# A change to a kernel

A Trainium2 kernel in raw Bass. Each change is traced through the code before it is run; then its result is given, and at the end why.

## The inputs

From the reference program:

~~~python
kernel_name = 'mk_conv_seq_d4_conv_nchw192_r4_7481a6'
~~~

The reference program's inputs, by name, type and shape:

~~~text
x: float32 [16, 48, 16, 16]
L0_conv_en_g: float32 [48]
L0_conv_en_b: float32 [48]
L0_conv_n1_g: float32 [6, 48]
L0_conv_n1_b: float32 [6, 48]
L0_conv_qkv_w: float32 [6, 144, 48]
L0_conv_qkv_b: float32 [6, 144]
L0_conv_proj_w: float32 [6, 48, 48]
L0_conv_proj_b: float32 [6, 48]
L0_conv_rpb: float32 [6, 225, 6]
L0_conv_n2_g: float32 [6, 48]
L0_conv_n2_b: float32 [6, 48]
L0_conv_fc1_w: float32 [6, 192, 48]
L0_conv_fc1_b: float32 [6, 192]
L0_conv_fc2_w: float32 [6, 48, 192]
L0_conv_fc2_b: float32 [6, 48]
L0_conv_fn_g: float32 [48]
L0_conv_fn_b: float32 [48]
L0_conv_conv_w: float32 [48, 48, 3, 3]
L1_conv_norm1_g: float32 [48]
L1_conv_norm1_b: float32 [48]
L1_conv_w_sed: float32 [16, 48, 48]
L1_conv_proj_w: float32 [48, 48]
L1_conv_proj_b: float32 [48]
L1_conv_norm2_g: float32 [48]
L1_conv_norm2_b: float32 [48]
L1_conv_fc1_w: float32 [48, 192]
L1_conv_fc1_b: float32 [192]
L1_conv_fc2_w: float32 [192, 48]
L1_conv_fc2_b: float32 [48]
L2_conv_w1: float32 [12, 48]
L2_conv_gamma: float32 [12]
L2_conv_beta: float32 [12]
L2_conv_running_mean: float32 [12]
L2_conv_running_var: float32 [12]
L2_conv_w2: float32 [432, 12]
L2_conv_b2: float32 [432]
L2_conv_bias: float32 [48]
L3_conv_W_in: float32 [96, 48]
L3_conv_W_dw: float32 [96, 1, 3, 3]
L3_conv_b_dw: float32 [96]
L3_conv_W_xd: float32 [16, 96]
L3_conv_W_w: float32 [1152, 16]
L3_conv_W_l: float32 [384, 16]
L3_conv_W_u: float32 [384, 16]
L3_conv_W_d: float32 [384, 16]
L3_conv_w_m: float32 [4]
L3_conv_grn_gamma: float32 [96]
L3_conv_grn_beta: float32 [96]
L3_conv_ln_w: float32 [96]
L3_conv_ln_b: float32 [96]
L3_conv_W_out: float32 [48, 96]
~~~

## The kernel

This version passes the check below. Parts that the changes do not touch are left out, as marked.

~~~python
import numpy as np
from contextlib import ExitStack
import concourse.bass as bass
from concourse import mybir
from concourse.alu_op_type import AluOpType as ALU
F32 = mybir.dt.float32
BF16 = mybir.dt.bfloat16
ACT = mybir.ActivationFunctionType
AX = mybir.AxisListType
B, C, IMG = 16, 48, 16
HEADS, HD, BLOCKS, MLP = 6, 8, 6, 192
N = 64
# ... lines 13 to 15 left out
FIN_BANK, CONV_BANK, BACK_BANK = (0, 1, 2, 3, 2, 3, 2, 3), (0, 1, 4, 5), (6, 2, 7, 3)
SLOTS = BLOCKS * CHUNKS
TILES = 4
SC = HEADS * N
HP = HEADS // 2
VW = 2 * HD
VO = SC // HD + HEADS
PADW = IMG + 2
# ... lines 24 to 27 left out
WIN = 113
KA = C + 1
# ... lines 30 to 33 left out
V_PROJ, V_PB, V_PCM, V_F1A, V_F1B, V_F2A, V_F2B, V_GA, V_GC, V_FB, V_YB = (int(n) for n in np.cumsum(
# ... lines 35 to 38 left out
Q_XD, Q_OUT, Q_ONE, Q_IND, Q_BDW, Q_LN, Q_GRN, Q_WM, Q_MASK = (int(n) for n in np.cumsum(
# ... lines 40 to 42 left out
U_W1, U_W2, U_BN, U_B2, U_BIAS = (int(n) for n in np.cumsum([0, 64, 4 * 112, 4, 4]))
L2_COLS = U_BIAS + 1
M_MEAN, M_VAR, M_GM, M_OUT, M_ALL = (int(n) for n in np.cumsum([0, 1, 1, 1, 2]))
A_YQ, A_LN, A_GUESS, A_SUM, A_OUT = 0, 3, 4, 5, 11
# ... lines 47 to 52 stand in the diff
    pass
def build(nc, x_tok, wpack, rpb_raw, mask_in, ident_in, ident2_in, en_in, fn_in,
          conv_in, sed_in, sign_in, l1_in, l2_in,
          front_in, taps_in, gates_in, l3_in, spread_in, out):
    with ExitStack() as ctx:
# ... lines 58 to 77 left out
        a2 = sb("a2", [64 + C, 8, PADW, PADW])
# ... lines 79 to 83 left out
        l2w = sb("l2w", [128, L2_COLS])
        neg_half8 = sb("neg_half8", [128, 16])
# ... lines 86 to 89 left out
        ypad = l01("ypad", [64 + C, B, PADW, PADW])
        conv_w = l01("conv_w", [64 + C, 6, 64])
        signs = l01("signs", [128, 288])
        l1w = l01("l1w", [128, L1_COLS])
# ... lines 94 to 107 left out
        for s in range(2):
# ... lines 109 to 122 left out
            t.g1, t.g2 = l0(f"ga{s}", [128, 2, 256]), l0(f"gb{s}", [128, 256])
# ... lines 124 to 130 left out
        g1 = l1("hid1", [128, 2, 3, 512])
        z2, xs2 = l1("z2", [128, 32, 64]), l1("xs2", [128, 4, 512])
# ... lines 133 to 135 left out
        st1 = l1("st1", [128, 4, 4, 8])
        pmean = l1("pmean", [128, 5])
        pooled = l1("pooled", [64 + C, 8])
        t2 = l1("t2", [64, 8])
        wt2 = l1("wt2", [64 + C, 4, 8])
        y2 = l1("y2", [128, 8, 256])
        x2 = l1("x2", [64 + C, 8, IMG, PADW])
        l1("above_sums", [128, 2560])
        a3 = [l1(f"a3{i}", [64 + C, 8, PADW, PADW]) for i in range(2)]
# ... lines 145 to 185 left out
        ld_sed, sed_ready, ld_late, conv_ready, late_set = (sem(n) for n in (
# ... lines 187 to 189 left out
        var_ready, rstd_ready, norm_ready, zT_done, xs_ready, bias_added = (sem(n) for n in (
            "var_ready", "rstd_ready", "norm_ready", "zT_done", "xs_ready", "bias_added"))
        dve_step, sed_done, h_ready, proj1_done, fc1_done, g1_ready, fc2_done, yb_ready, y2_ready = (sem(n) for n in (
            "dve_step", "sed_done", "h_ready", "proj1_done", "fc1_done", "g1_ready", "fc2_done", "yb_ready", "y2_ready"))
        pb_ready, pooled_ready, t_done, t_ready, wt_done, wt_ready, bn_ready, a_begun, a_ready = (sem(n) for n in (
            "pb_ready", "pooled_ready", "t_done", "t_ready", "wt_done", "wt_ready", "bn_ready", "a_begun", "a_ready"))
        ld_gates = sem("ld_gates")
        maps_copied = sems("maps_copied", 2)
# ... lines 198 to 224 left out
        B8 = [t[:, i, :] for t in (*sc_bank, hid_bank, y_bank, z_bank) for i in range(t.shape[1])]
# ... lines 226 to 232 left out
        def _(sp):
# ... lines 234 to 241 left out
            for dst, src in ((ident2[:], ident2_in), (fn_gb[:], fn_in), (perms[:], ident_in[:, 1:3])):
                sp.dma_start(dst, src).then_inc(ld_const, 16)
# ... lines 244 to 252 left out
            for dst, src in ((conv_w[:], conv_in), (l1w[:], l1_in), (l2w[:], l2_in), (front_w[:], front_in),
                             (taps_w[:], taps_in), (l3w[:], l3_in), (spread[:], spread_in)):
                sp.dma_start(dst, src).then_inc(ld_late, 16)
# ... lines 256 to 268 left out
        def _(pool):
# ... lines 270 to 277 left out
            def rstd_e(g):
                lo, hi = EMBED[g]
                pool.wait_ge(emb, 4 * g + 4)
                pool.tensor_tensor(ste[:, 2, TILES * lo:TILES * hi], ste[:, 1, TILES * lo:TILES * hi], neg_half[:, 0:TILES * (hi - lo)],
                                   ALU.pow).then_inc(emb_rstd, 1)
            def set_values():
# ... lines 284 to 286 left out
                for s, t in enumerate(st):
# ... lines 288 to 297 left out
            def rstd_a(n):
                if live(n):
                    pool.wait_ge(var1, n + 1)
                    pool.tensor_tensor(st[n % 2].sta[:, 1], st[n % 2].sta[:, 0], neg_half[:, 0:TILES], ALU.pow).then_inc(rstd1, 1)
            def rstd_b(n):
                if live(n):
                    pool.wait_ge(var2, n + 1)
                    pool.tensor_tensor(st[n % 2].stb[:, 1], st[n % 2].stb[:, 0], neg_half[:, 0:TILES], ALU.pow).then_inc(rstd2, 1)
            def add_b2(n):
                if live(n):
# ... lines 308 to 311 left out
                    b2 = weights(n)[:, W_B2:W_B2 + C].unsqueeze(1).to_broadcast([128, TILES, C])
                    pool.tensor_tensor(x, x, b2, ALU.add).then_inc(b2_added, 1)
            def rstd_f(c):
                pool.wait_ge(varf, c + 1)
                pool.tensor_tensor(stf[:, 1], stf[:, 0], neg_half[:, 0:TILES], ALU.pow).then_inc(rstdf, 1)
# ... lines 317 to 335 left out
            pool.wait_ge(y_dve, CHUNKS)
            pool.wait_ge(ld_late, 16 * 7)
            pool.memset(neg_half8[:], -0.5).then_inc(late_set, 1)
            pool.memset(half8[:], 0.5).then_inc(late_set, 1)
# ... lines 340 to 350 stand in the diff
                pool.wait_ge(norm_ready, e + 1)
                pool.tensor_tensor(chunk(xc1, e), chunk(xc1, e), l1w[:, V_PB:V_PB + C].unsqueeze(1).to_broadcast([128, 8, C]),
                                   ALU.add).then_inc(bias_added, 1)
            bn = [l2w[0:64, U_BN + k:U_BN + k + 1] for k in range(4)]
            for n, op in enumerate((
                    lambda: pool.tensor_scalar(bn[3], bn[3], EPS, None, ALU.add),
                    lambda: pool.tensor_tensor(bn[3], bn[3], neg_half8[0:64, 0:1], ALU.pow),
                    lambda: pool.tensor_tensor(bn[0], bn[0], bn[3], ALU.mult),
                    lambda: pool.tensor_tensor(bn[2], bn[2], bn[0], ALU.mult),
                    lambda: pool.tensor_tensor(bn[1], bn[1], bn[2], ALU.subtract),
                    lambda: pool.tensor_scalar(bn[0], bn[0], 1.0 / 256, None, ALU.mult))):
                if n:
                    pool.wait_ge(bn_ready, n)
# ... lines 364 to 381 stand in the diff
                pool.wait_ge(tail_act[hb], A_SUM + 6)
                pool.tensor_tensor(gxs[hb][:, 1, 0:6], gxs[hb][:, 0, 0:6], half8[:, 0:6], ALU.pow).then_inc(tail_pool[hb], 1)
            def accumulate(dst, src, done):
                pool.dma_start(dst, src, accum_op=ALU.add).then_inc(done, 16)
            def magnitudes(u):
                for k in range(2):
                    for h, (lo, hi) in enumerate(PIECES):
# ... lines 389 to 408 left out
        def _(dve):
# ... lines 410 to 412 left out
            def wide(ap, n):
                return ap.unsqueeze(2).to_broadcast([128, n, C])
# ... lines 415 to 427 left out
            def embed_finish(g):
# ... lines 429 to 434 left out
                dve.tensor_tensor(x, x, en_gb[:, 0].unsqueeze(1).to_broadcast([128, n, C]), ALU.mult).then_inc(emb_done, 1)
                dve.wait_ge(emb_done, 4 * g + 2)
                dve.tensor_tensor(x, x, en_gb[:, 1].unsqueeze(1).to_broadcast([128, n, C]), ALU.add).then_inc(emb_done, 1)
# ... lines 438 to 441 left out
            def centre(b):
# ... lines 443 to 446 left out
                dve.scalar_tensor_tensor(w, wmean[:].unsqueeze(2).to_broadcast([128, 6, C]), -1.0 / C, w,
# ... lines 448 to 462 left out
            def normal_a(n):
# ... lines 464 to 473 left out
                for half in range(2):
                    rows = slice(64 * half, 64 * half + 64)
# ... lines 476 to 481 left out
            def take_k(n):
                if live(n):
# ... lines 484 to 486 left out
                    dve.tensor_tensor(st[n % 2].k[:], hid_bank[0:120, 1, 0:256].unsqueeze(1).to_broadcast([120, 3, 256]),
                                      fn_gb[:, 2:5].unsqueeze(2).to_broadcast([120, 3, 256]), ALU.mult).then_inc(k_ready, 1)
            def take_v(n):
# ... lines 490 to 495 left out
                for b in range(2):
                    src = y_ps[64 * b:64 * b + 64, 0:4 * C].rearrange("p (q h c) -> p q h c", q=4, h=HP)
# ... lines 498 to 520 left out
            def divide(n):
# ... lines 522 to 528 left out
                dve.tensor_tensor(t.on[:, :, 0:C].rearrange("p q (h c) -> p q h c", c=HD),
                                  o[:, :, 0:C].rearrange("p q (h c) -> p q h c", c=HD),
                                  t.rd[:].unsqueeze(3).to_broadcast([128, 4, HEADS, HD]), ALU.mult).then_inc(on_ready, 1)
# ... lines 532 to 589 left out
            def fill(c):
                dve.wait_ge(pe_fin, c + 1)
                src = B8[FIN_BANK[c]][64:64 + C, 0:256].rearrange("p (b y x) -> p b y x", b=2, x=IMG)
                for s in range(2):
                    dst = ypad[64 * s:64 * s + C, 2 * c:2 * c + 2, 9 - s:17 - s, 1:1 + IMG]
# ... lines 595 to 614 left out
            for k in range(SLOTS + 6):
# ... lines 616 to 657 left out
                if 42 <= k < 50:
# ... lines 659 to 662 left out
                    dve.tensor_tensor(sw, sw, signs[:, ks].unsqueeze(2).to_broadcast([128, 36, 16]), ALU.mult).then_inc(sed_ready, 1)
# ... lines 664 to 689 left out
            def b8(ap):
                return ap.unsqueeze(2).to_broadcast([128, 8, C])
            def variance_1(e):
                step(dve.tensor_tensor(chunk(sq1, e), chunk(xc1, e), chunk(xc1, e), ALU.mult))
                step(dve.tensor_reduce(st1[:, e, 1], chunk(sq1, e), AX.X, ALU.add))
                dve.tensor_scalar(st1[:, e, 2], st1[:, e, 1], 1.0 / C, EPS, ALU.mult, ALU.add).then_inc(var_ready, 1)
            def first_norm(e):
                dve.wait_ge(back_done, e + 1)
                tokens = B8[BACK_BANK[e]][:].rearrange("p (t c) -> p t c", c=64)[:, :, 0:C]
                step(dve.tensor_reduce(st1[:, e, 0], tokens, AX.X, ALU.add))
                step(dve.scalar_tensor_tensor(chunk(xc1, e), b8(st1[:, e, 0]), -1.0 / C, tokens, ALU.mult, ALU.add))
                variance_1(e)
            def first_normal(e):
                dve.wait_ge(rstd_ready, e + 1)
                rstd = st1[:, e, 3].rearrange("p (i h) -> p i h", h=2).unsqueeze(3).to_broadcast([128, 4, 2, C])
                dve.tensor_tensor(z1[:, e].rearrange("p h (i c) -> p i h c", c=C), chunk(xc1, e).rearrange("p (i h) c -> p i h c", h=2),
                                  rstd, ALU.mult).then_inc(norm_ready, 1)
            def add_projected(e):
                dve.wait_ge(proj1_done, e + 1)
# ... lines 709 to 716 stand in the diff
                dve.tensor_copy(y2[:, 2 * e:2 * e + 2, :].rearrange("p b k -> p (b k)"), B8[CONV_BANK[e]][:]).then_inc(dve_maps, 1)
            take_map(1)
            for e in range(2):
                first_norm(e)
                first_normal(e)
            w = l1w[:, V_PROJ:V_PCM].rearrange("p (g c) -> p g c", c=C)
            step(dve.tensor_reduce(pmean[:], w, AX.X, ALU.add))
            dve.scalar_tensor_tensor(w, pmean[:].unsqueeze(2).to_broadcast([128, 5, C]), -1.0 / C, w, ALU.mult, ALU.add).then_inc(pb_ready, 1)
            dve.wait_ge(pb_ready, 1)
            step(dve.tensor_scalar(minus[:], ident[:], -1.0, None, ALU.mult))
            step(dve.tensor_tensor(taps_w[:], taps_w[:], front_w[:].unsqueeze(1).to_broadcast([64 + C, 6, DIN]), ALU.mult))
# ... lines 728 to 733 left out
            for g in (4, 5):
                cols = graw[:, g * 4 * DIN:(g + 1) * 4 * DIN].rearrange("p (d c) -> p d c", d=4)
                step(dve.tensor_tensor(cols, cols, l3w[:, Q_WM:Q_WM + 4].unsqueeze(2).to_broadcast([128, 4, DIN]), ALU.mult))
            step(dve.tensor_copy(gpart[0][:], graw[:]))
            step(dve.scalar_tensor_tensor(graw[:], gpart[0][:], l3w[:, Q_MASK:Q_MASK + 1], graw[:], ALU.mult, ALU.add))
            step(dve.tensor_copy(gpart[1][:], graw[:]))
# ... lines 740 to 773 stand in the diff
                dve.tensor_copy(xb[32:64, c, :], B8[PX_BANK[c]][32:64, :]).then_inc(xb_mid, 1)
            def first_magnitudes():
                for g in range(G):
                    cols = slice(512 * g, 512 * (g + 1))
# ... lines 778 to 796 left out
            def unit(u):
# ... lines 798 to 801 left out
                for i in range(6):
# ... lines 803 to 806 left out
                    dst = by_step((xd if d else ysum[hb])[:, 512 * g:512 * (g + 1)]) if i % 2 else states(g)
                    dve.tensor_tensor(dst, by_step(B8[3 + i % 3][:]), seen(hb, d, g), ALU.mult).then_inc(lud_taken, 1)
# ... lines 809 to 814 left out
                if u == 0:
                    dve.wait_ge(late_set, 10)
# ... lines 817 to 909 left out
        def _(act):
            def affine_a(n):
# ... lines 912 to 920 left out
                act.activation(t.xa[0:WIN], y_ps[0:WIN, 0:256], ACT.Identity, scale=w[0:WIN, W_GB:W_GB + 1],
                               bias=w[0:WIN, W_GB + 1:W_GB + 2]).then_inc(xa_ready, 1)
            def affine_b(n):
                if live(n):
# ... lines 925 to 929 left out
                    act.activation(t.xb[0:WIN], y_ps[0:WIN, 0:256], ACT.Identity, scale=w[0:WIN, W_GB + 2:W_GB + 3],
                                   bias=w[0:WIN, W_GB + 3:W_GB + 4]).then_inc(xb_in, 1)
            def take_q(n):
                if live(n):
# ... lines 934 to 936 left out
                    act.activation(st[n % 2].q[:], hid_bank[0:120, 0, 0:256], ACT.Copy, scale=HD ** -0.5).then_inc(q_ready, 1)
# ... lines 938 to 942 left out
            def take_PT(n, u):
                if live(n):
# ... lines 945 to 947 left out
                    act.activation(st[n % 2].pt[:, u::2].rearrange("p v h n -> p v (h n)"), sc_bank[u][:, :, 0:SC],
                                   ACT.Copy).then_inc(pt_ready[u], 1)
            def gelu_a(n):
                if live(n):
# ... lines 952 to 955 left out
                    act.activation(t.g1[:], hid_bank[:, :, 0:256], ACT.Gelu).then_inc(g1_made, 1)
            def gelu_b(n):
                if live(n):
# ... lines 959 to 962 left out
                    act.activation(t.g2[:], z_ps[:, 0:256], ACT.Gelu).then_inc(g2_made, 1)
            def fill(c):
                act.wait_ge(pe_fin, c + 1)
                src = B8[FIN_BANK[c]][0:C, 0:256].rearrange("p (b y x) -> p b y x", b=2, x=IMG)
                for s in range(2):
                    dst = ypad[64 * s:64 * s + C, 2 * c:2 * c + 2, 1 - s:9 - s, 1:1 + IMG]
                    op = act.activation(dst, src, ACT.Identity, scale=fn_gb[0:C, 0:1], bias=fn_gb[0:C, 1:2])
                op.then_inc(y_act, 1)
            def table_high(b):
                cols = slice(T_OFF[b], T_OFF[b] + SC * (1 + b % 2))
                act.wait_ge(ld_rpb[b], 16)
                act.activation(bias_hm[0:64, cols], rpb_sb[:, cols], ACT.Copy).then_inc(hi_done, 1)
            def table_middle(b):
# ... lines 976 to 978 left out
                act.activation(bias_hm[64:128, T_OFF[b]:T_OFF[b] + w], rest, ACT.Copy)
                for u in range(1 + b % 2):
                    op = act.activation(bias_lm[0:64, L_OFF[b] + w * u:L_OFF[b] + w * (u + 1)], rest, ACT.Copy)
# ... lines 982 to 1007 left out
            def take_map(e):
                act.wait_ge(conv_done, e + 1)
                act.activation(y2[:, 2 * e:2 * e + 2, :].rearrange("p b k -> p (b k)"), B8[CONV_BANK[e]][:], ACT.Copy).then_inc(act_maps, 1)
# ... lines 1011 to 1019 left out
            for e in range(4):
                act.wait_ge(zT_done, e + 1)
                for tiles, cols, col in ((slice(0, 4), slice(0, 256), V_GA), (slice(4, 6), slice(256, 384), V_GA + 2)):
                    act.activation(windows(tiles, e), B8[CONV_BANK[e]][:, cols].rearrange("p (y i x) -> p y i x", y=16, x=4), ACT.Identity,
                                   scale=l1w[:, col:col + 1], bias=l1w[:, col + 1:col + 2]).then_inc(xs_ready, 1)
# ... lines 1025 to 1027 left out
            for e in range(4):
                y = y2[0:64 + C, 2 * e:2 * e + 2, :].rearrange("p b k -> p (b k)")
                act.activation(y, y, ACT.Identity, bias=l1w[0:64 + C, V_YB:V_YB + 1]).then_inc(y2_ready, 1)
            by_row = hs[:].rearrange("p j (y i x) -> p j i y x", i=4, x=4)
            for b in range(3):
                act.wait_ge(sed_done, b + 1)
                for part in range(2):
                    if b < 2:
                        rows, dst = (slice(0, 96), by_row[0:96, 0, 2 * b:2 * b + 2]) if part == 0 else (slice(96, 128), by_row[64:96, 1, 2 * b:2 * b + 2])
# ... lines 1037 to 1060 stand in the diff
                    act.wait_ge(gate_done[k], 3 * u + g + 1)
                    if u == 1 and k and g == 0:
                        act.wait_ge(first_added, 6)
                    if u > 1 and k and g % 2 == 0:
                        act.wait_ge(sum_ready[g // 2], 32 * (u - 1))
# ... lines 1066 to 1068 left out
                    else:
                        act.activation(gate[u % 2][:, k, cols], B8[k][:], ACT.Copy).then_inc(gate_taken[k], 1)
            def first_guess(u):
                for h, (lo, hi) in enumerate(PIECES):
# ... lines 1073 to 1078 left out
                    act.activation(guess[:, lo:hi], gsum[u % 2][:, lo:hi], ACT.Ln, bias=gate_eps[:]).then_inc(guess_ready, 1)
                for h, (lo, hi) in enumerate(PIECES):
                    act.wait_ge(guess_ready, 4 * u + h + 1)
                    act.activation(guess[:, lo:hi], guess[:, lo:hi], ACT.Exp, scale=-1.0).then_inc(guess_ready, 1)
            def take_x3(m):
                hb, g = m // 3, m % 3
                act.wait_ge(x3_done, m + 1)
                cols = slice(512 * g, 512 * (g + 1))
                straight = x3[:, hb, cols].rearrange("p (x y b) -> p b y x", y=16, b=2)
                crossed = x3t[:, hb, cols].rearrange("p (y x b) -> p b y x", x=16, b=2)
                for dst in (straight, crossed):
                    act.activation(dst, B8[X3_BANK[m]][:].rearrange("p (b y x) -> p b y x", b=2, x=16), ACT.Identity,
                                   bias=l3w[:, Q_BDW + g:Q_BDW + g + 1]).then_inc(x3_ready, 1)
            def round_px(c):
                act.wait_ge(px_done, c + 1)
                act.activation(xb[:, c, :], B8[PX_BANK[c]][:], ACT.Copy).then_inc(px_hi, 1)
            def middle_px(c):
                act.wait_ge(px_rest, c + 1)
                act.activation(xb[32:64, c, :], B8[PX_BANK[c]][32:64, :], ACT.Copy).then_inc(xb_mid, 1)
            def low_px(c):
                act.wait_ge(px_last, c + 1)
                act.activation(xb[96:128, c, :], B8[PX_BANK[c]][96:128, :], ACT.Copy).then_inc(xb_low, 1)
            def split_px(cs):
                for take in (round_px, middle_px, low_px):
# ... lines 1103 to 1116 stand in the diff
            for g in range(G):
                take_gates(0, g)
            first_guess(0)
            def tail(hb, stages):
# ... lines 1121 to 1126 left out
                if 1 in stages:
                    r = mag[hb][:, 0:512]
                    act.wait_ge(tail_pe[hb], M_VAR + 1)
                    act.activation(r, B8[TAIL_BANK[hb] + 1][:], ACT.Ln, scale=1.0 / DIN, bias=fold[:, 9:10]).then_inc(tail_act[hb], 1)
                    act.wait_ge(tail_act[hb], A_LN + 1)
                    act.activation(r, r, ACT.Exp, scale=-0.5).then_inc(tail_act[hb], 1)
                if 2 in stages:
                    for g in range(G):
                        cols = slice(512 * g, 512 * (g + 1))
                        act.wait_ge(tail_dve[hb], D_YN + g + 1)
                        for b in range(2):
                            j = 2 * g + b
                            act.activation(yc[:, 512 * g + 256 * b:512 * g + 256 * b + 256], yqs[hb][:, cols].rearrange("p (q b) -> p b q", b=2)[:, b],
                                           ACT.Square, scale=l3w[:, Q_LN + g:Q_LN + g + 1], bias=l3w[:, Q_LN + G + g:Q_LN + G + g + 1],
                                           accum_out=gxs[hb][:, 0, j:j + 1]).then_inc(tail_act[hb], 1)
                if 3 in stages:
                    act.wait_ge(tail_dve[hb], D_V2 + 6)
                    for q in range(2):
                        act.wait_ge(tail_pe[hb], M_OUT + q + 1)
                        act.activation(ob[hb][:, q], B8[TAIL_BANK[hb] + q][0:64 + C, :], ACT.Copy).then_inc(tail_act[hb], 1)
            for u in range(1, 8):
# ... lines 1148 to 1153 left out
                if u == 1:
                    take_x3(3)
                    take_x3(4)
                if u == 2:
                    take_x3(5)
# ... lines 1159 to 1165 left out
        def _(pe):
# ... lines 1167 to 1183 left out
            def project_qk(n):
# ... lines 1185 to 1192 left out
                for part, col in enumerate((W_Q, W_K)):
                    op = pe.matmul(hid_bank[0:120, part, 0:256], w[0:WIN, col:col + 120], t.xa[0:WIN, :], start=True, stop=True)
# ... lines 1195 to 1207 left out
            def bias(n, u):
# ... lines 1209 to 1217 left out
                for r in range(2):
                    for part in range(2):
                        if shifted(n):
                            off = (T_OFF[b], L_OFF[b] + 768 * u)[part] + SC * r
                            rhs = (bias_hm, bias_lm)[part][:, off:off + SC]
                            dst = sc_bank[u][:, r, 0:SC]
                        else:
                            off = (T_OFF[b], L_OFF[b])[part] + 192 * r
                            rhs = (bias_hm, bias_lm)[part][:, off:off + 192].unsqueeze(1).to_broadcast([128, 2, 192])
                            dst = sc_bank[u][:, r, 0:SC].rearrange("p (v c) -> p v c", v=2)
                        pe.matmul(dst, ident2[:], rhs, start=(part == 0), stop=(part == 1))
            def scores(n):
# ... lines 1230 to 1234 left out
                for v in range(2):
                    for b in range(2):
                        for r in range(2):
                            for u in range(2):
                                rows, cols = slice(64 * r + 32 * u, 64 * r + 32 * u + 24), slice(128 * v + 64 * b, 128 * v + 64 * b + 64)
# ... lines 1240 to 1271 left out
            def values_T(n):
# ... lines 1273 to 1277 left out
                for v in range(2):
# ... lines 1279 to 1282 left out
                    else:
                        dst = cols[:, :, 0:4:3]
# ... lines 1285 to 1315 left out
            def fc1_a(n):
# ... lines 1317 to 1324 left out
                for u in range(2):
                    rows = slice(64 * u, 64 * u + KA)
                    op = pe.matmul(hid_bank[:, u, 0:256], weights(n)[rows, W_1A:W_1A + 128], st[n % 2].xb[rows, :], start=True, stop=True)
                op.then_inc(pe_f1a, 1)
            def fc2(n):
# ... lines 1330 to 1334 left out
                for b in range(2):
                    pe.matmul(z_ps[:, 96 * b:96 * b + 96], t.g2[:, 128 * b:128 * b + 128], w[:, W_2B:W_2B + 96], start=True, stop=True,
                              skip_group_check=True)
                    for u in range(2):
                        col = 96 * b + C * u
# ... lines 1340 to 1377 left out
            for k in range(SLOTS + 4):
# ... lines 1379 to 1385 left out
                bias(k - 1, 0)
                bias(k - 1, 1)
# ... lines 1388 to 1415 left out
            for e in range(4):
                bank = B8[CONV_BANK[e]]
                pe.wait_ge(norm_ready, e + 1)
# ... lines 1419 to 1423 left out
                op.then_inc(zT_done, 1)
            pe.wait_ge(xs_ready, 8)
# ... lines 1426 to 1434 left out
            for e in range(4):
                dst = B8[4 + e][:, 0:8 * C].rearrange("p (i h c) -> p i h c", h=2, c=C)
                for h in range(2):
                    for j in range(2):
                        op = pe.matmul(dst[:, 2 * j:2 * j + 2, h], hs[:, j, tokens_of(e, h)], l1w[0:96, V_PROJ + 96 * j:V_PROJ + 96 * j + 96],
                                       start=True, stop=True)
                op.then_inc(proj1_done, 1)
            for e in range(4):
                for i in range(4):
# ... lines 1444 to 1485 stand in the diff
                for i in range(4):
                    op = pe.matmul(B8[bk][32 * i:32 * i + 32, :], gw[:, q, u % 4, cols], xb[:, 4 * hb + i, :], start=True, stop=True)
                op.then_inc(done, 1)
            def gates(u, groups=range(G)):
# ... lines 1490 to 1503 left out
            def conv3(*ms):
                for m in ms:
                    hb = m // 3
                    for h in range(2):
                        pe.wait_ge(maps_copied[h], 4 * hb + 4)
# ... lines 1509 to 1512 left out
                for part in range(2):
                    for kx in range(3):
                        for order in (ms, ) if part else [(m,) for m in ms]:
                            for i in range(4):
                                for m in order:
                                    hb, g = m // 3, m % 3
                                    j = 4 * (i % 2) + 2 * hb
                                    if part == 0:
                                        rows, ky, tap = slice(0, 64 + C), 0, kx
                                    elif m == ms[0]:
                                        rows, ky, tap = slice(0, C), 2, 3 + kx
                                    else:
                                        rows, ky, tap = slice(64, 64 + C), 1, 3 + kx
                                    op = pe.matmul(B8[X3_BANK[m]][32 * i:32 * i + 32, :], taps_w[rows, tap, 32 * g:32 * g + 32],
                                                   a3[i // 2][rows, j:j + 2, ky:ky + 16, kx:kx + 16],
# ... lines 1528 to 1530 left out
            def project_px(cs):
# ... lines 1532 to 1538 left out
                for g in range(G):
                    for c in cs:
                        rows = slice(32 * (c % 4), 32 * (c % 4) + 32)
                        op = pe.matmul(B8[PX_BANK[c]][:], l3w[rows, Q_XD + 128 * g:Q_XD + 128 * (g + 1)],
                                       x3[rows, c // 4, 512 * g:512 * (g + 1)], start=(g == 0), stop=(g == G - 1))
# ... lines 1544 to 1563 left out
            def tail(hb, stages):
# ... lines 1565 to 1586 left out
                if 3 in stages:
                    for q in range(2):
                        for g in range(G):
                            pe.wait_ge(tail_dve[hb], D_V2 + 2 * g + 2)
                            col = Q_OUT + 112 * (2 * g + q)
                            op = pe.matmul(B8[TAIL_BANK[hb] + q][0:112, :], l3w[:, col:col + 112], ysum[hb][:, 512 * g:512 * (g + 1)],
# ... lines 1593 to 1598 stand in the diff
            for u in range(8):
                in_gates(u)
                if u == 0:
                    gates(1, (0,))
# ... lines 1603 to 1659 left out
def pack_l0(qkv_w, qkv_b, proj_w, proj_b, n1_g, n1_b, n2_g, n2_b, fc1_w, fc1_b, fc2_w, fc2_b):
    wp = np.zeros((BLOCKS, 128, W_COLS), np.float32)
    for l in range(BLOCKS):
        w = wp[l]
        for u in range(2):
            ch, one = slice(64 * u, 64 * u + C), 64 * u + C
            for h in range(HEADS):
                for part, col in enumerate((W_Q, W_K)):
                    src, dst = slice(C * part + HD * h, C * part + HD * h + HD), slice(col + 64 * (h // 3) + 32 * u + HD * (h % 3), col + 64 * (h // 3) + 32 * u + HD * (h % 3) + HD)
                    w[ch, dst], w[one, dst] = qkv_w[l][src].T, qkv_b[l][src]
            dst = slice(W_V + C * u, W_V + C * u + C)
            w[ch, dst], w[one, dst] = qkv_w[l][96:144].T, qkv_b[l][96:144]
            w[ch, W_1A:W_1A + 128], w[one, W_1A:W_1A + 128] = fc1_w[l][0:128].T, fc1_b[l][0:128]
            dst = slice(W_1B + 64 * u, W_1B + 64 * u + 64)
            w[ch, dst], w[one, dst] = fc1_w[l][128:192].T, fc1_b[l][128:192]
            dst = slice(W_PROJ + C * u, W_PROJ + C * u + C)
            w[ch, dst], w[one, dst] = proj_w[l].T, proj_b[l]
            w[64 * u:64 * u + 64, W_2B + C * u:W_2B + C * u + C] = fc2_w[l][:, 128:192].T
            for j, a in enumerate((n1_g, n1_b, n2_g, n2_b)):
# ... lines 1679 to 1683 left out
def sedenion_signs():
    def conj(x):
        return x if len(x) == 1 else np.concatenate([conj(x[:len(x) // 2]), -x[len(x) // 2:]])
    def mult(a, b):
# ... lines 1688 to 1690 left out
        a1, a2, b1, b2 = a[:h], a[h:], b[:h], b[h:]
# ... lines 1692 to 1694 left out
def late_arrays(inp):
# ... lines 1696 to 1702 left out
    rows = np.arange(128)
# ... lines 1704 to 1758 left out
        rows = slice(32 * i, 32 * i + 32)
# ... lines 1760 to 1781 left out
    bias, mask = bias_layout(l0["rpb"])
# ... lines 1783 to 1820 left out
~~~

## The check

Each version is built for the chip and then run in the instruction-level simulator with its race detector on. The run must end, and the outputs must be finite and agree with the reference within bounds. A version can fail by a data race, a semaphore race, a deadlock, NaN or inf, wrong values, a read of memory that it has not written, or a refusal by the build. The simulator fills memory that was never written with NaN and refuses most reads of bytes that still belong to an earlier tile.

## Change 1, to the kernel above

~~~diff
--- before.py
+++ after.py
@@ -47,6 +47,8 @@
 D_YC, D_YN, D_V2, D_ALL = (int(n) for n in np.cumsum([0, 3, 3, 6]))
 X3_BANK = (3, 6, 7, 6, 7, 6)
 TAIL_BANK = (6, 0)
+PAIR_ORDER = (0, 2, 1, 3)
+POOL_BANK = (0, 2, 1, 0)
 PX_BANK = (4, 5, 6, 7, 6, 7, 6, 7)
 Y_ADDED = [16 * (2 * u + 1 - u // 4) for u in range(7)]
 class Step:
@@ -340,11 +342,11 @@
             pool.memset(gate_eps[:], GATE_EPS).then_inc(late_set, 1)
             pool.memset(z2[:, :, C:64], 0.0).then_inc(late_set, 1)
             pool.wait_ge(late_set, 4)
-            def rstd_1(k, e):
-                pool.wait_ge(var_ready, 4 * k + e + 1)
+            def rstd_1(e):
+                pool.wait_ge(var_ready, e + 1)
                 pool.tensor_tensor(st1[:, e, 3], st1[:, e, 2], neg_half8[:, 0:8], ALU.pow).then_inc(rstd_ready, 1)
             for e in range(4):
-                rstd_1(0, e)
+                rstd_1(e)
             pool.tensor_tensor(l1w[:, V_YB:V_YB + 1], l1w[:, V_YB:V_YB + 1], l1w[:, V_YB + 1:V_YB + 2], ALU.add).then_inc(yb_ready, 1)
             pool.wait_ge(pb_ready, 1)
             for e in range(4):
@@ -364,18 +366,21 @@
                 op().then_inc(bn_ready, 1)
             for t in (x2, a2, *a3):
                 pool.memset(t[:], 0.0).then_inc(late_set, 1)
-            for e in range(4):
-                rstd_1(1, e)
+            for k in range(4):
+                pool.wait_ge(var_ready, 4 + k + 1)
+                pool.tensor_tensor(st1[:, PAIR_ORDER[k], 3], st1[:, PAIR_ORDER[k], 2], neg_half8[:, 0:8], ALU.pow).then_inc(rstd_ready, 1)
             pool.wait_ge(late_set, 8)
-            for p, e in enumerate((0, 2, 1, 3)):
-                pool.wait_ge(a_ready, 6 * p + 6)
-                for shift in range(2):
-                    src = a2[64:64 + C, 2 * e:2 * e + 2, shift:PADW, :]
-                    dst = a3[1][64 * shift:64 * shift + C, 2 * e:2 * e + 2, 0:PADW - shift, :]
-                    if p or shift:
-                        pool.wait_ge(maps_copied[1], 2 * p + shift)
-                    pool.tensor_copy(dst, src).then_inc(maps_copied[1], 1)
-            pool.wait_ge(maps_copied[1], 8)
+            for k, e in enumerate(PAIR_ORDER):
+                pool.wait_ge(a_ready, 6 * k + 6)
+                for half in range(2):
+                    if k == 1 and half == 0:
+                        continue
+                    for shift in range(2):
+                        src = a2[64 * half:64 * half + C, 2 * e:2 * e + 2, shift:PADW, :]
+                        dst = a3[half][64 * shift:64 * shift + C, 2 * e:2 * e + 2, 0:PADW - shift, :]
+                        pool.tensor_copy(dst, src).then_inc(maps_copied[half], 1)
+            for half in range(2):
+                pool.wait_ge(maps_copied[half], 8)
             for row in (0, LINE - 2):
                 pool.memset(hst[:, :, :, row:row + 2], 0.0).then_inc(late_set, 1)
             def tail_norms(hb):
@@ -709,8 +714,9 @@
                 dve.wait_ge(bias_added, e + 1)
                 xc = chunk(xc1, e).rearrange("p t c -> p (t c)")
                 step(dve.tensor_tensor(xc, B8[4 + e][:, 0:8 * C], xc, ALU.add))
-            def second_normal(e):
-                dve.wait_ge(rstd_ready, 4 + e + 1)
+            def second_normal(k):
+                e = PAIR_ORDER[k]
+                dve.wait_ge(rstd_ready, 4 + k + 1)
                 dve.tensor_tensor(chunk(z2, e)[:, :, 0:C], chunk(xc1, e), b8(st1[:, e, 3]), ALU.mult).then_inc(norm_ready, 1)
             def take_map(e):
                 dve.wait_ge(conv_done, e + 1)
@@ -740,34 +746,50 @@
             step(dve.scalar_tensor_tensor(gates_w[:], gpart[1][:], l3w[:, Q_MASK + 1:Q_MASK + 2], graw[:], ALU.mult, ALU.add))
             add_projected(0)
             variance_1(0)
-            for e in (1, 2, 3):
+            for e in PAIR_ORDER[1:]:
                 add_projected(e)
             second_normal(0)
-            for e in (1, 2, 3):
-                variance_1(e)
-                if e > 1:
-                    second_normal(e - 1)
+            for k in (1, 2, 3):
+                variance_1(PAIR_ORDER[k])
+                if k > 1:
+                    second_normal(k - 1)
             second_normal(3)
-            dve.wait_ge(late_set, 5)
-            for e in range(4):
+            def second_maps(k):
+                e = PAIR_ORDER[k]
                 dve.wait_ge(y2_ready, e + 1)
-                dve.wait_ge(fc2_done, e + 1)
+                dve.wait_ge(fc2_done, k + 1)
                 step(dve.tensor_tensor(x2_pair(e), B8[e][0:64 + C, :].rearrange("p (i y x) -> p i y x", i=4, x=4),
                                        y2[0:64 + C, 2 * e:2 * e + 2, :].rearrange("p b (y x i) -> p i (b y) x", x=4, i=4), ALU.add))
                 dve.tensor_reduce(pooled[:, 2 * e:2 * e + 2], x2[:, 2 * e:2 * e + 2, :, 1:1 + IMG], AX.XY, ALU.add).then_inc(pooled_ready, 1)
-            dve.wait_ge(wt_done, 1)
-            dve.tensor_tensor(wt2[:], B8[5][0:112, 0:32].rearrange("p (t b) -> p t b", t=4),
-                              l2w[0:112, U_B2:U_B2 + 4].unsqueeze(2).to_broadcast([112, 4, 8]), ALU.add).then_inc(wt_ready, 1)
-            dve.wait_ge(wt_ready, 1)
-            for p, j0 in enumerate((0, 4, 2, 6)):
+            def tap_weights(k):
+                e = PAIR_ORDER[k]
+                dve.wait_ge(wt_done, k + 1)
+                dve.tensor_tensor(wt2[:, :, 2 * e:2 * e + 2], B8[POOL_BANK[k]][0:112, 8:16].rearrange("p (t b) -> p t b", t=4),
+                                  l2w[0:112, U_B2:U_B2 + 4].unsqueeze(2).to_broadcast([112, 4, 2]), ALU.add).then_inc(wt_ready, 1)
+            def row_taps(k):
+                j0 = 2 * PAIR_ORDER[k]
+                dve.wait_ge(wt_ready, k + 1)
                 for tap in range(3):
                     for j in (j0, j0 + 1):
                         if tap:
-                            dve.wait_ge(a_ready, 6 * p + 2 * tap - 1 + j - j0)
+                            dve.wait_ge(a_ready, 6 * k + 2 * tap - 1 + j - j0)
                         else:
-                            dve.wait_ge(a_begun, 2 * p + j - j0 + 1)
+                            dve.wait_ge(a_begun, 2 * k + j - j0 + 1)
                         dve.scalar_tensor_tensor(a2[:, j, 2:17, 1:17], x2[:, j, 0:15, tap:tap + 16], wt2[:, tap, j:j + 1],
                                                  a2[:, j, 2:17, 1:17], ALU.mult, ALU.add).then_inc(a_ready, 1)
+            dve.wait_ge(late_set, 5)
+            second_maps(0)
+            second_maps(1)
+            tap_weights(0)
+            row_taps(0)
+            second_maps(2)
+            tap_weights(1)
+            row_taps(1)
+            second_maps(3)
+            tap_weights(2)
+            tap_weights(3)
+            row_taps(2)
+            row_taps(3)
             dve.wait_ge(a_ready, 24)
             def middle_px(c):
                 dve.wait_ge(px_rest, c + 1)
@@ -1037,24 +1059,44 @@
                     else:
                         rows, dst = slice(64 * part, 64 * part + 64), by_row[0:64, 1, part::2]
                     act.activation(dst, B8[b][rows, :].rearrange("p (m y x) -> p m y x", m=2, x=4), ACT.Gelu).then_inc(h_ready, 1)
-            for e in range(4):
-                act.wait_ge(zT_done, 4 + e + 1)
+            def second_affine(k):
+                e = PAIR_ORDER[k]
+                act.wait_ge(zT_done, 4 + k + 1)
                 act.activation(xs2[0:64 + C, e, :], B8[4][0:64 + C, :], ACT.Identity, scale=l1w[0:64 + C, V_GC:V_GC + 1],
                                bias=l1w[0:64 + C, V_GC + 1:V_GC + 2]).then_inc(xs_ready, 1)
-                if e > 1:
-                    act.wait_ge(fc2_done, e - 1)
-                for u in range(3):
-                    act.wait_ge(fc1_done, 3 * e + u + 1)
-                    act.activation(g1[:, e % 2, u, :], B8[5 + u][:], ACT.Gelu,
+            def gelu_late(k, us):
+                if k > 1:
+                    act.wait_ge(fc2_done, k - 1)
+                for u in us:
+                    act.wait_ge(fc1_done, 3 * k + u + 1)
+                    act.activation(g1[:, k % 2, u, :], B8[5 + u][:], ACT.Gelu,
                                    bias=l1w[:, V_FB + u // 2:V_FB + u // 2 + 1]).then_inc(g1_ready, 1)
+            def squeeze_act(k):
+                e = PAIR_ORDER[k]
+                act.wait_ge(t_done, k + 1)
+                act.activation(t2[:, 2 * e:2 * e + 2], B8[POOL_BANK[k]][0:64, 0:2], ACT.Relu, scale=l2w[0:64, U_BN:U_BN + 1],
+                               bias=l2w[0:64, U_BN + 1:U_BN + 2]).then_inc(t_ready, 1)
+            def first_tap(k):
+                act.wait_ge(wt_ready, k + 1)
+                for j in (2 * PAIR_ORDER[k], 2 * PAIR_ORDER[k] + 1):
+                    act.activation(a2[:, j, 1:17, 1:17], x2[:, j, :, 0:16], ACT.Identity, scale=wt2[:, 3, j:j + 1],
+                                   bias=l2w[0:112, U_BIAS:U_BIAS + 1]).then_inc(a_begun, 1)
+            second_affine(0)
+            gelu_late(0, (0, 1))
+            second_affine(1)
+            gelu_late(0, (2,))
             act.wait_ge(bn_ready, 6)
-            act.wait_ge(t_done, 1)
-            act.activation(t2[:], B8[4][0:64, 0:8], ACT.Relu, scale=l2w[0:64, U_BN:U_BN + 1], bias=l2w[0:64, U_BN + 1:U_BN + 2]).then_inc(t_ready, 1)
-            act.wait_ge(late_set, 8)
-            act.wait_ge(wt_ready, 1)
-            for j in (0, 1, 4, 5, 2, 3, 6, 7):
-                act.activation(a2[:, j, 1:17, 1:17], x2[:, j, :, 0:16], ACT.Identity, scale=wt2[:, 3, j:j + 1],
-                               bias=l2w[0:112, U_BIAS:U_BIAS + 1]).then_inc(a_begun, 1)
+            for k in range(1, 4):
+                if k > 1:
+                    squeeze_act(k - 2)
+                gelu_late(k, (0, 1))
+                if k < 3:
+                    second_affine(k + 1)
+                gelu_late(k, (2,))
+                if k == 2:
+                    act.wait_ge(late_set, 8)
+                if k > 1:
+                    first_tap(k - 2)
             def take_gates(u, g):
                 cols = slice(512 * g, 512 * (g + 1))
                 for k in range(3):
@@ -1103,14 +1145,18 @@
                     for c in cs:
                         take(c)
             act.preload_act_table_set("natural_log_exp_and_others")
-            for p, e in enumerate((0, 2, 1, 3)):
-                act.wait_ge(a_ready, 6 * p + 6)
-                for shift in range(2):
-                    src = a2[0:C, 2 * e:2 * e + 2, shift:PADW, :]
-                    dst = a3[0][64 * shift:64 * shift + C, 2 * e:2 * e + 2, 0:PADW - shift, :]
-                    act.activation(dst.rearrange("p b y x -> p b (y x)"), src.rearrange("p b y x -> p b (y x)"), ACT.Copy).then_inc(maps_copied[0], 1)
-            for m in range(3):
-                take_x3(m)
+            act.wait_ge(a_ready, 12)
+            for shift in range(2):
+                src = a2[0:C, 2 * PAIR_ORDER[1]:2 * PAIR_ORDER[1] + 2, shift:PADW, :]
+                dst = a3[0][64 * shift:64 * shift + C, 2 * PAIR_ORDER[1]:2 * PAIR_ORDER[1] + 2, 0:PADW - shift, :]
+                act.activation(dst.rearrange("p b y x -> p b (y x)"), src.rearrange("p b y x -> p b (y x)"), ACT.Copy).then_inc(maps_copied[0], 1)
+            squeeze_act(2)
+            squeeze_act(3)
+            take_x3(0)
+            take_x3(1)
+            first_tap(2)
+            first_tap(3)
+            take_x3(2)
             for take in (round_px, low_px):
                 for c in range(4):
                     take(c)
@@ -1444,42 +1490,60 @@
                     for h in range(2):
                         pe.matmul(B8[e][64 * h:64 * h + 64, 128 * i:128 * i + 128], l1w[0:96, V_PCM + 64 * i:V_PCM + 64 * i + 64],
                                   hs[:, i // 2, tokens_of(e, h)], start=(i == 0), stop=False, skip_group_check=True)
-            def second_T(e):
-                pe.wait_ge(norm_ready, 4 + e + 1)
-                if e:
-                    pe.wait_ge(xs_ready, 8 + e)
+            def second_T(k):
+                e = PAIR_ORDER[k]
+                pe.wait_ge(norm_ready, 4 + k + 1)
+                if k:
+                    pe.wait_ge(xs_ready, 8 + k)
                 for i in range(4):
                     pair = z2[:, 8 * e + 2 * i:8 * e + 2 * i + 2, :].rearrange("p h k -> p (h k)")
                     op = pe.transpose(B8[4][0:112, 128 * i:128 * i + 128], pair[:, 0:112], ident[:])
                 op.then_inc(zT_done, 1)
-            def fc1_late(e):
-                pe.wait_ge(xs_ready, 8 + e + 1)
-                for u in range(3):
-                    if e:
-                        pe.wait_ge(g1_ready, 3 * (e - 1) + u + 1)
+            def fc1_late(k, us):
+                pe.wait_ge(xs_ready, 8 + k + 1)
+                for u in us:
+                    if k:
+                        pe.wait_ge(g1_ready, 3 * (k - 1) + u + 1)
                     rows, col = ((slice(0, C), V_F1A), (slice(64, 64 + C), V_F1A), (slice(0, 64 + C), V_F1B))[u]
-                    pe.matmul(B8[5 + u][:], l1w[rows, col:col + 128], xs2[rows, e, :], start=True, stop=True).then_inc(fc1_done, 1)
-            def fc2_late(e):
+                    pe.matmul(B8[5 + u][:], l1w[rows, col:col + 128], xs2[rows, PAIR_ORDER[k], :], start=True, stop=True).then_inc(fc1_done, 1)
+            def fc2_images(k):
                 for h in range(2):
-                    pe.wait_ge(g1_ready, 3 * e + h + 1)
-                    pe.matmul(B8[e][64 * h:64 * h + C, :], l1w[:, V_F2A:V_F2A + C], g1[:, e % 2, h, :], start=False, stop=False,
+                    pe.wait_ge(g1_ready, 3 * k + h + 1)
+                    pe.matmul(B8[PAIR_ORDER[k]][64 * h:64 * h + C, :], l1w[:, V_F2A:V_F2A + C], g1[:, k % 2, h, :], start=False, stop=False,
                               skip_group_check=True)
-                pe.wait_ge(g1_ready, 3 * e + 3)
-                pe.matmul(B8[e][0:64 + C, :], l1w[:, V_F2B:V_F2B + 64 + C], g1[:, e % 2, 2, :], start=False, stop=True,
+            def fc2_rest(k):
+                pe.wait_ge(g1_ready, 3 * k + 3)
+                pe.matmul(B8[PAIR_ORDER[k]][0:64 + C, :], l1w[:, V_F2B:V_F2B + 64 + C], g1[:, k % 2, 2, :], start=False, stop=True,
                           skip_group_check=True).then_inc(fc2_done, 1)
+            def squeeze(k):
+                e = PAIR_ORDER[k]
+                pe.wait_ge(pooled_ready, k + 1)
+                pe.matmul(B8[POOL_BANK[k]][0:64, 0:2], l2w[0:112, U_W1:U_W1 + 64], pooled[:, 2 * e:2 * e + 2], start=True, stop=True).then_inc(t_done, 1)
+            def excite(k):
+                e = PAIR_ORDER[k]
+                pe.wait_ge(t_ready, k + 1)
+                for tap in range(4):
+                    op = pe.matmul(B8[POOL_BANK[k]][0:112, 8 + 2 * tap:10 + 2 * tap], l2w[0:64, U_W2 + 112 * tap:U_W2 + 112 * (tap + 1)],
+                                   t2[:, 2 * e:2 * e + 2], start=True, stop=True)
+                op.then_inc(wt_done, 1)
             second_T(0)
-            for e in range(4):
-                fc1_late(e)
-                if e < 3:
-                    second_T(e + 1)
-                fc2_late(e)
-            pe.wait_ge(pooled_ready, 4)
-            pe.matmul(B8[4][0:64, 0:8], l2w[0:112, U_W1:U_W1 + 64], pooled[:], start=True, stop=True).then_inc(t_done, 1)
-            pe.wait_ge(t_ready, 1)
-            for tap in range(4):
-                op = pe.matmul(B8[5][0:112, 8 * tap:8 * tap + 8], l2w[0:64, U_W2 + 112 * tap:U_W2 + 112 * (tap + 1)], t2[:],
-                               start=True, stop=True)
-            op.then_inc(wt_done, 1)
+            fc1_late(0, (0, 1, 2))
+            second_T(1)
+            for k in range(4):
+                fc2_images(k)
+                if 0 < k < 3:
+                    squeeze(k - 1)
+                if k < 3:
+                    fc1_late(k + 1, (0, 1))
+                fc2_rest(k)
+                if k < 3:
+                    fc1_late(k + 1, (2,))
+                if 0 < k < 3:
+                    excite(k - 1)
+                if k < 2:
+                    second_T(k + 2)
+            squeeze(2)
+            squeeze(3)
             gw = gates_w[:].rearrange("p (g d c) -> p g d c", g=6, d=4)
             def gate_mm(u, g, q, bk, done):
                 hb, cols = u // 4, slice(32 * g, 32 * g + 32)
@@ -1593,6 +1657,8 @@
                                            start=(g == 0), stop=(g == G - 1))
                         op.then_inc(tail_pe[hb], 1)
             conv3(0, 1)
+            excite(2)
+            excite(3)
             conv3(2)
             project_px(range(4))
             gates(0)
~~~

### Trace

1. The diff, hunk by hunk.
- Constants: `PAIR_ORDER = (0, 2, 1, 3)`, `POOL_BANK = (0, 2, 1, 0)`.
- Pool `rstd_1`: the first four keep their counts. The later four use `var_ready` 5..8 on `st1[:, PAIR_ORDER[k]]`.
- Pool copies: both halves of `a2` into `a3[half]`, without half 0 of k=1. Inner waits go, and both `maps_copied` are awaited at 8.
- DVE `second_normal` and the variance loop go in pair order.
- DVE: `second_maps`, `tap_weights`, `row_taps` interleaved. Touches `pooled`, `wt2`, `a2`, banks 0 to 3.
- ACT: `second_affine`, `gelu_late`, `squeeze_act`, `first_tap`.
- ACT tail: a copy for k=1, then squeeze 2 and 3, `take_x3(0)`, `take_x3(1)`, `first_tap(2)`, `first_tap(3)`, `take_x3(2)`.
- PE: split fc1/fc2, per-pair `squeeze`/`excite`; `excite(2)`, `excite(3)` after `conv3(0, 1)`.

2. Normalisation order. DVE runs variance 0, adds for pairs 2, 1, 3, normal k=0, variance 2, variance 1, normal k=1, variance 3, normals k=2 and k=3. Pool increments `rstd_ready` to 5..8 in the same order, and `second_normal(k)` waits `4 + k + 1`. `add_projected` waits 1, 3, 2, 4 on `proj1_done`; each is at least its own pair's count. All four adds precede `norm_ready` 5, so banks 4 to 7 have been read before `second_T(0)` and `fc1_late(0)` write them.

3. Do PE and ACT deadlock in the first trips? PE: `second_T(0)`; `fc1_late(0)` waits `xs_ready` 9; `second_T(1)` waits 9. ACT: affine 0, gelu (0; 0,1), affine 1 at `zT_done` 6, gelu (0; 2), `bn_ready` 6. The Pool bn chain depends only on earlier events. PE k=0: images need `g1_ready` 1, 2; `fc1_late(1,(0,1))` needs `xs_ready` 10, set by affine 1; `fc2_rest(0)` needs 3; `second_T(2)` needs `xs_ready` 10. All are issued earlier on ACT.

4. Middle trip, PE k=1. Images need `g1_ready` 4, 5. `squeeze(0)` needs `pooled_ready` 1, from `second_maps(0)` at `fc2_done` 1. `fc1_late(2,(0,1))` needs `xs_ready` 11, from ACT k=1's affine 2 (`zT_done` 7, already issued). `excite(0)` needs `t_ready` 1, the first operation of ACT k=2, which needs only `t_done` 1. `second_T(3)` then gives `zT_done` 8 for affine 3. ACT then ends k=2 with `late_set` 8 and `first_tap(0)`. `late_set` is 4 before the four memsets, hence 8 after. `wt_ready` 1 needs `second_maps(1)` (`fc2_done` 2, PE k=1) and `wt_done` 1. No cycle.

5. Last trips. PE k=2: `squeeze(1)` at `pooled_ready` 2, `fc1_late(3)` at `xs_ready` 12, `excite(1)` at `t_ready` 2, the first operation of ACT k=3. ACT k=3 gelu needs `fc1_done` 10..12, and (2,) is issued before `excite(1)`. `first_tap(1)` needs `wt_ready` 2; DVE reaches it after `row_taps(0)` (`a_begun` 2), `second_maps(2)` (`fc2_done` 3) and `wt_done` 2. `second_maps(3)` needs `fc2_done` 4, after `g1_ready` 12. PE then passes `squeeze(2)` at `pooled_ready` 3 and `squeeze(3)` at 4.

6. Can `excite(2)` behind `conv3(0, 1)` close a cycle? `conv3` waits 4 on each `maps_copied`. [0] gets 2 from Pool k=0 and 2 from ACT at `a_ready` 12; [1] gets 4 from Pool k=0 and k=1. `row_taps(1)` gives `a_ready` 12 without `excite(2)`. ACT next takes `t_done` 3 and 4, already issued, so `t_ready` reaches 4. `take_x3(0)`, `take_x3(1)` need only `conv3(0, 1)`; `first_tap(2)` needs `excite(2)`. Open.

7. `maps_copied[0]` has two incrementing engines. Can Pool k=2 stand in for ACT's two in the wait for 4? Pool k=2 waits `a_ready` 18, which needs `wt_ready` 3, which needs `excite(2)`, issued on PE after that wait. It cannot. At 8 all increments are needed: 2 + 2 + 2 on Pool and 2 on ACT for [0]; 8 on Pool for [1].

8. The removed waits between Pool copies. The Trainium skill warns that Pool instructions do not order Q7 cores against each other when one reads what another core wrote. Sources are `a2`, destinations `a3`. Shifts write partitions 0:48 and 64:112, pairs write different free ranges, and the memsets are awaited by `late_set` 8. No copy reads another's output. `hst` is cleared only after both counts reach 8, hence after every copy's read of `a2`.

9. PSUM bank reuse. `squeeze(0)`: bank 0, whose sums `second_maps(0)` read before `pooled_ready` 1. `squeeze(1)`: bank 2, pair 2, `pooled_ready` 2. `squeeze(2)`: bank 1, pair 1, `pooled_ready` 3. `squeeze(3)`: bank 0 again; `tap_weights(0)` read it and `row_taps(0)` waited `wt_ready` 1 before `second_maps(3)` gave `pooled_ready` 4. Closed by that chain. `excite` writes columns 8:16 after ACT has read 0:2 (`t_ready`). The Trainium skill says the first-matmul flag clears bits, not data, so four starting matmuls in disjoint columns keep earlier taps. `[112, 4, 2]` matches 8:16 and the `wt2` slice.

10. Bank 3 under `conv3(0, 1)`: `second_maps(3)` reads it after `row_taps(1)`, so `maps_copied` alone would not protect it. `squeeze(3)` on PE waited `pooled_ready` 4 first. Bank 6 was read by gelus covered by `g1_ready` 12.

11. Banks 0 and 1 under `gates(0)`. DVE reads them in `tap_weights(2)` and `(3)`. ACT waits `wt_ready` 4 in `first_tap(3)` before `take_x3(2)`; `project_px` consumes group 2 of `x3`, so a full `x3_ready` wait there orders PE. The wait line is left out; its read of group 2 makes it necessary in the passing version too. Bank 2's read precedes `pooled_ready` 4.

12. SBUF slices. `g1[:, k % 2]`: gelu k=2 waits `fc2_done` 1, k=3 waits 2. `t2`, `pooled`, `wt2` columns are written per pair before use. `a_begun` follows `2k + 1` and `2k + 2`; `a_ready` runs 6 per pair, so Pool's `6 * k + 6` fits. `y2_ready` waits 1, 3, 2, 4 each cover their pair.

13. Does the earlier `take_x3(0)` overwrite live bytes? Formerly ACT had seen `a_ready` 24; now only 12 plus `t_done` 4. `y2`, `z2`, `xs2`, `g1` are finished by then, but `x2` and `wt2` are still needed for pairs 1 and 3. The placement of `x3` and `x3t` is left out, so overlap with `x2` is not shown. `a2` was already read by Pool beside `take_x3` before the change.

14. Weighing. No cycle, miscount or PSUM overwrite follows from the printed lines. The riskiest PSUM reuse is bank 0 by `squeeze(3)`, closed by `pooled_ready` 4 behind `wt_ready` 1. The remaining risk is the unseen placement of `x3` against `x2`, which would be a race. The forecast is a pass.

Verdict before the run: it passes the check (chance of passing: 76 in 100).

### Result

The version passed the check.

## Why change 1 passed

A near version failed with a semaphore race:

~~~text
SemaphoreRace: Activation (I-6463) increments semaphore 221:maps_copied0 from 2 to 3 and is not ordered after Pool (I-520)'s wait for it >= 1, which can be met by Pool (I-518) (incremented it to 1) and also by this update: on hardware the wait may pass after either.
~~~

From that version to this one:

~~~diff
--- before.py
+++ after.py
@@ -371,18 +371,13 @@
                 pool.tensor_tensor(st1[:, PAIR_ORDER[k], 3], st1[:, PAIR_ORDER[k], 2], neg_half8[:, 0:8], ALU.pow).then_inc(rstd_ready, 1)
             pool.wait_ge(late_set, 8)
-            copied = [0, 0]
             for k, e in enumerate(PAIR_ORDER):
                 pool.wait_ge(a_ready, 6 * k + 6)
                 for half in range(2):
                     if k == 1 and half == 0:
-                        copied[0] += 2
                         continue
                     for shift in range(2):
                         src = a2[64 * half:64 * half + C, 2 * e:2 * e + 2, shift:PADW, :]
                         dst = a3[half][64 * shift:64 * shift + C, 2 * e:2 * e + 2, 0:PADW - shift, :]
-                        if copied[half]:
-                            pool.wait_ge(maps_copied[half], copied[half])
                         pool.tensor_copy(dst, src).then_inc(maps_copied[half], 1)
-                        copied[half] += 1
             for half in range(2):
                 pool.wait_ge(maps_copied[half], 8)
~~~

The fragile point is `maps_copied[0]`, which now has two incrementing engines. Pool makes six increments, for k = 0, 2 and 3. Activation makes two, for k = 1, after `act.wait_ge(a_ready, 12)`.

In the near version Pool also waited between its own copies with `pool.wait_ge(maps_copied[half], copied[half])`. Its wait for >= 1 (I-520) was meant for Pool's I-518. Nothing ordered Activation's I-6463 after that wait or after I-518, so either increment could meet it, as the message states. The rule behind the message: an increment that a wait does not count, but that could meet it in place of one it counts, must be ordered after that wait or after the increments that the wait counts.

The passing version drops those intermediate waits. No copy reads another's output: all read `a2` and write `a3` at distinct places. Pool's only remaining wait on these semaphores is `pool.wait_ge(maps_copied[half], 8)`. For `maps_copied[0]` it needs all 6 + 2 increments, and for `maps_copied[1]` all eight of Pool's.

PE's first wait for 4 in `conv3(0, 1)` needs Pool's first two and Activation's two. Pool's k = 2 copies need `a_ready` 18, hence `wt_ready` 3, hence `excite(2)`, which is issued after that wait. The repeated wait for 4 in `conv3(2)` follows one already met on PE.

On a chip. No chip run of this version is shown, and a pass in the simulator leaves that open.

The trace in hindsight. The forecast was right. Step 7 decided it: it found the two incrementing engines and recounted 2 + 2 + 2 on Pool plus 2 on Activation. Step 8 judged the removed Pool waits only as data ordering; it did not note that such waits on `maps_copied[0]` would race with Activation's increments, which the near run shows. Step 7 covered only the first wait for 4, not the repeated one in `conv3(2)`. Step 11 rested on a left-out `x3_ready` wait, and step 13 left the placement of `x3` against `x2` open. The pass settles both doubts for the simulator's checks; the left-out lines that do so remain unseen.

To carry over. When part of a copy loop moves to a second engine but keeps its semaphore, check every intermediate wait on that semaphore: each must need the new increments, or they must be ordered after it or after the increments it counts. Drop such a wait only if no copy reads or overwrites another's output or overwrites what another reads, or if another wait or an explicit drain orders those copies.
